# A change to a kernel

A Trainium2 kernel in raw Bass. Each change is traced through the code before it is run; then its result is given, and at the end why.

## The inputs

From the reference program:

~~~python
kernel_name = 'mk_perceiver_d1_seqx_r8_2c7224'
~~~

The reference program's inputs, by name, type and shape:

~~~text
x: float32 [64, 64, 128]
ctx_1024: float32 [64, 128, 128]
mask_Bx1x1xS2_ik0: int32 [64, 1, 1, 128]
L0_xattn_Wq: float32 [128, 128]
L0_xattn_bq: float32 [128]
L0_xattn_Wk: float32 [128, 128]
L0_xattn_bk: float32 [128]
L0_xattn_Wv: float32 [128, 128]
L0_xattn_bv: float32 [128]
L0_xattn_Wo: float32 [128, 128]
L0_xattn_bo: float32 [128]
L0_attn_Wq: float32 [128, 512]
L0_attn_Wk: float32 [128, 512]
L0_attn_Wv: float32 [128, 128]
L0_attn_Wg: float32 [128, 128]
L0_attn_Wgk1: float32 [128, 16]
L0_attn_Wgk2: float32 [16, 512]
L0_attn_bgk2: float32 [512]
L0_attn_Wo: float32 [128, 128]
L0_attn_gnw: float32 [32]
L0_ffn_router_w: float32 [128, 8]
L0_ffn_router_b: float32 [8]
L0_ffn_w1: float32 [8, 128, 1024]
L0_ffn_w2: float32 [8, 512, 128]
~~~

## The kernel

This version passes the check below. Parts that the changes do not touch are left out, as marked.

~~~python
from contextlib import ExitStack
import concourse.bass as bass
from concourse import mybir
F32 = mybir.dt.float32
BF16 = mybir.dt.bfloat16
I32 = mybir.dt.int32
ALU = mybir.AluOpType
ACT = mybir.ActivationFunctionType
AX = mybir.AxisListType
P = 128
B, SQ, D = 64, 64, 128
SK = 128
H, DH = 16, 8
EPS = 1e-5
SCALE = DH ** -0.5
MASKED = -1000000000.0
NT = B * SQ // P
NU = 4
ROW = 2 * D + 2
VW = 32
def cross_attention(nc, rows, xres, ident, wts, slots, later, x, ctx_in, mask, Wq, bq, Wk, bk, Wv, bv, Wo, bo, ident_in, heads_in):
    x_t = x.rearrange("(n b) s d -> n (b s) d", b=2)
    ctx_t = ctx_in.rearrange("(n b) k d -> n k b d", b=2)
    mask_t = mask.rearrange("(n b) a c k -> n (a c) (b k)", b=2)
    with ExitStack() as ctx:
        def sb(name, shape, dt=F32):
            return ctx.enter_context(nc.sbuf_tensor(name, shape, dt))
        def psum(name):
            return ctx.enter_context(nc.psum_tensor(name, [P, 512], F32))
        def sem(name):
            return ctx.enter_context(nc.semaphore(name))
# ... lines 32 to 55 left out
        S = [psum("S0"), psum("S1")]
        PT = [psum("PT0"), psum("PT1")]
        TB = psum("TB")
        KO = psum("KO")
        VY = psum("VY")
        OB = psum("OB")
# ... lines 62 to 64 left out
        s = {n: sem(n) for n in (
            "stats_ready", "aggr_ready", "veps_ready", "rstd_ready", "xn_ready", "turned", "turned_out",
            "kv_ready", "kv_out", "q_ready", "q_out", "k_out", "q_spread", "mask_ready", "residual_ready", "logits_ready", "max_ready",
            "dif_ready", "prob_ready", "pt_ready", "pt_out", "pv_ready", "osum_ready", "o_turned", "rc_ready", "on_ready", "ot_ready",
            "ot_out", "y_ready", "x1_ready")}
        NCONST = 11
        block = ctx.enter_context(nc.Block())
        def run(eng, step, tail):
            for i in range(3):
                step(i, i % 2)
            with eng.Fori(3, NT - 3, 2) as i:
                step(i, 1)
                step(i + 1, 0)
            for i in range(NT - 3, NT):
                step(i, i % 2)
            tail(NT)
        def from_(i, k):
            return not isinstance(i, int) or i >= k
        def has(i, k):
            return not isinstance(i, int) or i + k < NT
        def half(i, p):
            return i // 2 if isinstance(i, int) else (i - p) // 2
# ... lines 87 to 91 left out
            def load(i, p):
                sp.dma_start(xres[:, bass.ds(i, 1), :], x_t[bass.ds(i, 1)].rearrange("n p d -> p n d")).then_inc(tile_in[p], 16)
                sp.dma_start(cin[:, p], ctx_t[bass.ds(i, 1)].rearrange("n k b d -> k (n b) d")).then_inc(tile_in[p], 16)
                if True:
                    sp.dma_start(mki[0:1, p, :], mask_t[bass.ds(i, 1)].rearrange("n a c -> (n a) c")).then_inc(tile_in[p], 16)
# ... lines 97 to 105 left out
        def _(pool):
# ... lines 107 to 111 left out
            nc.gpsimd.memset(pad[:, :], 0.0).then_inc(ones_set, 1)
            pool.wait_ge(ones_set, 5)
            nc.gpsimd.memset(pad[:, 2 * D:2 * D + 1].bitcast(I32), 1 << 20).then_inc(ones_set, 1)
            pool.wait_ge(ones_set, 6)
            pool.dma_start(slots.rearrange("(n p) w -> p n w", p=P),
                           pad[:, :].rearrange("p (a w) -> p a w", a=1).broadcast_to([P, slots.shape[0] // P, ROW])).then_inc(wts["cleared"], 16)
            pool.wait_ge(const_in, 16 * NCONST)
            def power(i, p):
                pool.wait_ge(s["veps_ready"], i + 1)
                nc.gpsimd.tensor_tensor(rstd[:, p:p + 1], veps[:, p:p + 1], halfs[:, :], ALU.pow).then_inc(s["rstd_ready"], 1)
            def prepare(i, p):
                pool.wait_ge(tile_in[p], 48 * (half(i, p) + 1))
                if from_(i, 2):
                    pool.wait_ge(s["logits_ready"], NU * (i - 1))
                pool.wait_ge(s["stats_ready"], i + 1)
                pool.wait_ge(s["xn_ready"], i + 1)
                nc.gpsimd.tensor_tensor(xres[:, bass.ds(i, 1), :], xres[:, bass.ds(i, 1), :],
                                        bor[:, :].rearrange("p (n d) -> p n d", n=1), ALU.add).then_inc(s["residual_ready"], 1)
                nc.gpsimd.tensor_scalar(mkb[:, p, :], mki[:, p, :], MASKED, None, ALU.mult).then_inc(s["mask_ready"], 1)
            def spread(i, p):
                pool.wait_ge(s["q_out"], i + 1)
                if from_(i, 2):
                    pool.wait_ge(s["logits_ready"], NU * (i - 1))
                for b in range(2):
                    nc.gpsimd.tensor_tensor(
                        qm[:, p, b, :, :],
                        qt[:, p, SQ * b:SQ * b + SQ].rearrange("p (a c) -> p a c", a=1).broadcast_to([P, H, SQ]),
                        heads[:, :].rearrange("p (c a) -> p c a", a=1).broadcast_to([P, H, SQ]),
                        ALU.mult).then_inc(s["q_spread"], 1)
            power(0, 0)
            prepare(0, 0)
            power(1, 1)
            prepare(1, 1)
            spread(0, 0)
            for i in range(2, 4):
                spread(i - 1, 1 - i % 2)
                power(i, i % 2)
                prepare(i, i % 2)
            with pool.Fori(4, NT - 1, 2) as i:
                for p in range(2):
                    spread(i + p - 1, 1 - p)
                    power(i + p, p)
                    prepare(i + p, p)
            spread(NT - 1, 1)
        @block.scalar
        def _(act):
            for dst, src in ((bqc[:, :], bq.rearrange("(p a) -> p a", a=1)), (bkc[:, :], bk.rearrange("(p a) -> p a", a=1)),
                             (bvr[:, :], bv.rearrange("(a n) -> a n", a=1).broadcast_to([P, P])),
                             (bor[:, :], bo.rearrange("(a n) -> a n", a=1).broadcast_to([P, D]))):
                act.dma_start(dst, src).then_inc(const_in, 16)
            wo_v = Wo.rearrange("(j t d) n -> t j d n", j=8, t=2)
            for t in range(2):
                act.dma_start(wo2[:, t, :], wo_v[t]).then_inc(const_in, 16)
            act.preload_act_table_set("natural_log_exp_and_others")
            for dst, src in later:
                act.dma_start(dst, src).then_inc(wts["loaded"], 16)
            def exp(i, u):
                n = NU * i + u
                act.wait_ge(s["dif_ready"], n + 1)
                if from_(i, 1):
                    act.wait_ge(s["pt_ready"], n - 3)
                nc.scalar.activation(prob[:, u, :], dif[:, u, :], ACT.Exp).then_inc(s["prob_ready"], 1)
            def evacuate(i, u):
                n = NU * i + u
                act.wait_ge(s["pt_ready"], n + 1)
                if from_(i, 1):
                    act.wait_ge(s["pv_ready"], n - 3)
                nc.scalar.activation(pts[:, u, :], PT[u % 2][:, :], ACT.Copy).then_inc(s["pt_out"], 1)
            def turned_out(i, p):
                act.wait_ge(s["turned"], i + 1)
                if from_(i, 2):
                    act.wait_ge(s["q_ready"], i - 1)
                nc.scalar.activation(xt[:, p, :], TB[:, 0:384], ACT.Copy).then_inc(s["turned_out"], 1)
            def k_out(i, p):
                act.wait_ge(s["kv_ready"], i + 1)
                if from_(i, 2):
                    act.wait_ge(s["logits_ready"], NU * (i - 1))
                nc.scalar.activation(kt[:, p, :], KO[:, 0:256], ACT.Identity, bias=bkc[:, :]).then_inc(s["k_out"], 1)
            def q_out(i, p):
                act.wait_ge(s["q_ready"], i + 1)
                if from_(i, 2):
                    act.wait_ge(s["q_spread"], 2 * (i - 1))
                nc.scalar.activation(qt[:, p, :], TB[:, 384:512], ACT.Identity, bias=bqc[:, :]).then_inc(s["q_out"], 1)
            def ot_out(i):
                act.wait_ge(s["ot_ready"], i + 1)
                if from_(i, 1):
                    act.wait_ge(s["y_ready"], i)
                nc.scalar.activation(ot[:, :, :, :], KO[0:64, 256:512].rearrange("p (b t q) -> p t b q", b=2, t=2),
                                     ACT.Copy).then_inc(s["ot_out"], 1)
            def o_out(i):
                act.wait_ge(s["pv_ready"], NU * (i + 1))
                if from_(i, 1):
                    act.wait_ge(s["o_turned"], i)
                nc.scalar.activation(osum[:, :], OB[:, :], ACT.Copy).then_inc(s["osum_ready"], 1)
            def step(i, p):
                if from_(i, 1):
                    exp(i - 1, 3)
                    evacuate(i - 1, 2)
                if has(i, 1):
                    turned_out(i + 1, 1 - p)
                if from_(i, 2):
                    ot_out(i - 2)
                exp(i, 0)
                if from_(i, 1):
                    evacuate(i - 1, 3)
                if has(i, 1):
                    q_out(i + 1, 1 - p)
                exp(i, 1)
                if has(i, 1):
                    k_out(i + 1, 1 - p)
                evacuate(i, 0)
                if from_(i, 1):
                    o_out(i - 1)
                exp(i, 2)
                evacuate(i, 1)
            def tail(i):
                exp(i - 1, 3)
                evacuate(i - 1, 2)
                ot_out(i - 2)
                evacuate(i - 1, 3)
                o_out(i - 1)
                ot_out(i - 1)
            turned_out(0, 0)
            k_out(0, 0)
            q_out(0, 0)
            run(act, step, tail)
        @block.vector
        def _(dve):
            def unit(i, u):
                n = NU * i + u
                lg = S[u % 2][:, :].rearrange("p (c k) -> p c k", k=SK)
                dve.wait_ge(s["logits_ready"], n + 1)
                nc.vector.tensor_reduce(mx[:, u % 2, :], lg, AX.X, ALU.max).then_inc(s["max_ready"], 1)
                dve.wait_ge(s["max_ready"], n + 1)
                if from_(i, 1):
                    dve.wait_ge(s["prob_ready"], n - 3)
                nc.vector.tensor_tensor(dif[:, u, :].rearrange("p (c k) -> p c k", k=SK), lg,
                                        mx[:, u % 2, :].rearrange("p (c a) -> p c a", a=1).broadcast_to([P, 4, SK]),
                                        ALU.subtract).then_inc(s["dif_ready"], 1)
            def norm(i, p):
                dve.wait_ge(tile_in[p], 48 * (half(i, p) + 1))
                xin = xres[:, bass.ds(i, 1), :]
                nc.vector.bn_stats(stats[:, p, :], xin.rearrange("p n d -> p (n d)")).then_inc(s["stats_ready"], 1)
                dve.wait_ge(s["stats_ready"], i + 1)
            def aggregate(i, p):
                nc.vector.bn_aggr(aggr[:, p, :], stats[:, p, :]).then_inc(s["aggr_ready"], 1)
                dve.wait_ge(s["aggr_ready"], i + 1)
                nc.vector.tensor_scalar(veps[:, p:p + 1], aggr[:, p, 1:2], EPS, None, ALU.add).then_inc(s["veps_ready"], 1)
            def scale(i, p):
                dve.wait_ge(s["rstd_ready"], i + 1)
                if from_(i, 2):
                    dve.wait_ge(s["turned"], i - 1)
                nc.vector.tensor_scalar(xn[:, p, :].rearrange("p (n d) -> p n d", n=1), xres[:, bass.ds(i, 1), :],
                                        aggr[:, p, 0:1], rstd[:, p:p + 1], ALU.subtract, ALU.mult).then_inc(s["xn_ready"], 1)
            def kv_out(i, p):
                dve.wait_ge(s["kv_ready"], i + 1)
                if from_(i, 2):
                    dve.wait_ge(s["pv_ready"], NU * (i - 1))
                for b in range(2):
                    nc.vector.tensor_tensor(vx[:, p, b, :, 0:16],
                                            VY[:, P * b:P * b + P].rearrange("p (j w) -> p j w", j=8),
                                            bvr[:, :].rearrange("p (j w) -> p j w", j=8), ALU.add).then_inc(s["kv_out"], 1)
            def divide(i):
                dve.wait_ge(s["o_turned"], i + 1)
                if from_(i, 1):
                    dve.wait_ge(s["ot_ready"], i)
                nc.vector.reciprocal(rc[:, :].rearrange("p (b u j) -> p b u j", b=2, j=2), o_ps[:, :, :, :, 16]).then_inc(s["rc_ready"], 1)
                dve.wait_ge(s["rc_ready"], i + 1)
                for t in range(2):
                    r = slice(64 * t, 64 * t + 64)
                    for b in range(2):
                        nc.vector.tensor_tensor(on[r, b, :].rearrange("p (u j d) -> p u j d", u=NU, j=2), o_ps[r, b, :, :, 8 * t:8 * t + 8],
                                                rc[r, 8 * b:8 * b + 8].rearrange("p (u j a) -> p u j a", j=2, a=1).broadcast_to([64, NU, 2, 8]),
                                                ALU.mult).then_inc(s["on_ready"], 1)
            def add(i):
                dve.wait_ge(s["y_ready"], i + 1)
                dve.wait_ge(s["residual_ready"], i + 1)
                nc.vector.tensor_tensor(xres[:, bass.ds(i, 1), :], VY[:, 256:384].rearrange("p (n d) -> p n d", n=1),
                                        xres[:, bass.ds(i, 1), :], ALU.add).then_inc(s["x1_ready"], 1)
            def step(i, p):
                unit(i, 0)
                if has(i, 2):
                    norm(i + 2, p)
                unit(i, 1)
                if has(i, 1):
                    kv_out(i + 1, 1 - p)
                unit(i, 2)
                if has(i, 2):
                    aggregate(i + 2, p)
                if from_(i, 2):
                    add(i - 2)
                if has(i, 2):
                    scale(i + 2, p)
                unit(i, 3)
                if from_(i, 1):
                    divide(i - 1)
            def tail(i):
                add(i - 2)
                divide(i - 1)
                add(i - 1)
            dve.wait_ge(const_in, 16 * NCONST)
            dve.wait_ge(ones_set, 4)
            for i in range(2):
                norm(i, i)
                aggregate(i, i)
                scale(i, i)
            kv_out(0, 0)
            run(dve, step, tail)
        @block.tensor
        def _(pe):
            def logits(i, u, p):
                n = NU * i + u
                if u == 0:
                    pe.wait_ge(s["q_spread"], 2 * (i + 1))
                    pe.wait_ge(s["k_out"], i + 1)
                    pe.wait_ge(s["mask_ready"], i + 1)
                if from_(i, 1) or u >= 2:
                    pe.wait_ge(s["dif_ready"], n - 1)
                nc.tensor.matmul(S[u % 2][:, :], onesb[:, :],
                                 mkb[:, p, :].rearrange("p (b a k) -> p b a k", b=2, a=1).broadcast_to([P, 2, 2, SK]),
                                 start=True, stop=False)
                for b in range(2):
                    for jj in range(2):
                        c = (2 * b + jj) * SK
                        last = nc.tensor.matmul(S[u % 2][:, c:c + SK],
                                                qm[:, p, b, 4 * u + 2 * jj:4 * u + 2 * jj + 2, :].rearrange("p c q -> p (c q)"),
                                                kt[:, p, SK * b:SK * b + SK], start=False, stop=(b == 1 and jj == 1))
                last.then_inc(s["logits_ready"], 1)
            def turn_prob(i, u):
                n = NU * i + u
                pe.wait_ge(s["prob_ready"], n + 1)
                if from_(i, 1) or u >= 2:
                    pe.wait_ge(s["pt_out"], n - 1)
                for c in range(4):
                    last = nc.tensor.transpose(PT[u % 2][:, c * P:c * P + P], prob[:, u, c * P:c * P + P], ident[:, :])
                last.then_inc(s["pt_ready"], 1)
            def values(i, u, p):
                n = NU * i + u
                pe.wait_ge(s["pt_out"], n + 1)
                if u == 0:
                    pe.wait_ge(s["kv_out"], 2 * (i + 1))
                if u == 0 and from_(i, 1):
                    pe.wait_ge(s["on_ready"], 4 * i)
                for b in range(2):
                    for jj in range(2):
                        k = 2 * b + jj
                        last = nc.tensor.matmul(OB[32 * k:32 * k + 32, u * P:u * P + P], vx[:, p, b, 2 * u + jj, :],
                                                pts[:, u, k * P:k * P + P], start=True, stop=True, tile_position=(0, 32 * k))
                last.then_inc(s["pv_ready"], 1)
            def turn_sums(i):
                pe.wait_ge(s["osum_ready"], i + 1)
                for u in range(NU):
                    last = nc.tensor.transpose(OB[:, u * P:u * P + P], osum[:, u * P:u * P + P], ident[:, :])
                last.then_inc(s["o_turned"], 1)
            def turn(i, p):
                pe.wait_ge(s["xn_ready"], i + 1)
                pe.wait_ge(tile_in[p], 48 * (half(i, p) + 1))
                if from_(i, 1):
                    pe.wait_ge(s["q_out"], i)
                for b in range(2):
                    nc.tensor.transpose(TB[:, b * P:b * P + P], cin[:, p, b, :], ident[:, :])
                nc.tensor.transpose(TB[:, 256:384], xn[:, p, :], ident[:, :]).then_inc(s["turned"], 1)
            def keys_values(i, p):
                pe.wait_ge(s["turned_out"], i + 1)
                if from_(i, 1):
                    pe.wait_ge(s["kv_out"], 2 * i)
                    pe.wait_ge(s["k_out"], i)
                if from_(i, 3):
                    pe.wait_ge(s["ot_out"], i - 2)
                if from_(i, 4):
                    pe.wait_ge(s["x1_ready"], i - 3)
                nc.tensor.matmul(KO[:, 0:256], wk[:, :], xt[:, p, 0:256], start=True, stop=True)
                for b in range(2):
                    last = nc.tensor.matmul(VY[:, b * P:b * P + P], xt[:, p, b * P:b * P + P], wv[:, :],
                                            start=True, stop=True)
                last.then_inc(s["kv_ready"], 1)
            def queries(i, p):
                pe.wait_ge(s["turned_out"], i + 1)
                nc.tensor.matmul(TB[:, 384:512], wq[:, :], xt[:, p, 256:384], start=True, stop=True).then_inc(s["q_ready"], 1)
            def output_divided(i):
                pe.wait_ge(s["on_ready"], 4 * (i + 1))
                pe.wait_ge(s["k_out"], (i + 3) if has(i, 2) else NT)
            def turn_output(i):
                for b in range(2):
                    last = nc.tensor.transpose(KO[0:64, 256 + b * P:384 + b * P], on[:, b, :], ident[:, :])
                last.then_inc(s["ot_ready"], 1)
            def project(i):
                pe.wait_ge(s["ot_out"], i + 1)
                pe.wait_ge(s["kv_out"], 2 * (i + 4) if has(i, 3) else 2 * NT)
                for t in range(2):
                    last = nc.tensor.matmul(VY[:, 256:384], ot[:, t, :, :].rearrange("p b q -> p (b q)"), wo2[:, t, :],
                                            start=(t == 0), stop=(t == 1))
                last.then_inc(s["y_ready"], 1)
            def step(i, p):
                logits(i, 0, p)
                if from_(i, 2):
                    output_divided(i - 2)
                if from_(i, 1):
                    turn_prob(i - 1, 2)
                if from_(i, 2):
                    turn_output(i - 2)
                if from_(i, 1):
                    values(i - 1, 0, 1 - p)
                if has(i, 1):
                    turn(i + 1, 1 - p)
                logits(i, 1, p)
                if from_(i, 1):
                    turn_prob(i - 1, 3)
                    values(i - 1, 1, 1 - p)
                if has(i, 1):
                    queries(i + 1, 1 - p)
                    keys_values(i + 1, 1 - p)
                if from_(i, 1):
                    values(i - 1, 2, 1 - p)
                logits(i, 2, p)
                turn_prob(i, 0)
                if from_(i, 1):
                    values(i - 1, 3, 1 - p)
                if from_(i, 2):
                    project(i - 2)
                logits(i, 3, p)
                turn_prob(i, 1)
                if from_(i, 1):
                    turn_sums(i - 1)
            def tail(i):
                output_divided(i - 2)
                turn_prob(i - 1, 2)
                turn_output(i - 2)
                values(i - 1, 0, 1)
                values(i - 1, 1, 1)
                turn_prob(i - 1, 3)
                values(i - 1, 2, 1)
                project(i - 2)
                values(i - 1, 3, 1)
                turn_sums(i - 1)
                output_divided(i - 1)
                turn_output(i - 1)
                project(i - 1)
            pe.wait_ge(const_in, 16 * NCONST)
            pe.wait_ge(ones_set, 4)
            turn(0, 0)
            keys_values(0, 0)
            queries(0, 0)
            run(pe, step, tail)
def linear_attention(nc, xres, ident, wts):
    HG, DK, DV, LR = 4, 128, 32, 16
    NB = B * SQ // 512
    T4 = 512 // P
    with ExitStack() as ctx:
        def sb(name, shape, dt=F32):
            return ctx.enter_context(nc.sbuf_tensor(name, shape, dt))
        def psum(name):
            return ctx.enter_context(nc.psum_tensor(name, [P, 512], F32))
        def sem(name):
            return ctx.enter_context(nc.semaphore(name))
# ... lines 467 to 482 left out
        Z, Q, K, A, O, T, U, V = (psum("g" + n) for n in "ZQKAOTUV")
# ... lines 484 to 489 left out
        NSET = 7
        block = ctx.enter_context(nc.Block())
        def run(eng, step, tail):
            for c in range(3):
                step(c)
            with eng.Fori(3, NB - 2, 1) as c:
                step(c)
            step(NB - 2)
            step(NB - 1)
            tail(NB)
        def from_(c, k):
            return c >= k if isinstance(c, int) else k <= 3
        def has(c, k):
            return c + k < NB if isinstance(c, int) else k <= 2
        def cols(t, c):
            return t[:, bass.ds(c, 1), :].rearrange("p a n -> p (a n)")
        @block.gpsimd
        def _(pool):
# ... lines 508 to 513 left out
            def keep(c):
                pool.wait_ge(s["turned_out"], c + 1)
                nc.gpsimd.tensor_copy(cols(xt, c), xs[:, :]).then_inc(s["x_kept"], 1)
            def power(c):
                pool.wait_ge(s["veps_ready"], c + 1)
                nc.gpsimd.tensor_tensor(rstd[:, :], veps[:, :], halfs[:, 0:T4], ALU.pow).then_inc(s["rstd_ready"], 1)
            def total(n, par):
                pool.wait_ge(s["log_ready"], n + 1)
                nc.gpsimd.tensor_tensor(neg[:, par, :], neg[:, par, :], mag[:, par, :], ALU.add).then_inc(s["tot_ready"], 1)
            def gate_total(c):
                pool.wait_ge(s["glog_ready"], c + 1)
                nc.gpsimd.tensor_tensor(gneg[:, :], gneg[:, :], gmag[:, :], ALU.add).then_inc(s["gsum_ready"], 1)
            def rms_power(c):
                pool.wait_ge(s["meps_ready"], c + 1)
                nc.gpsimd.tensor_tensor(rms[:, :], meps[:, :], halfs[:, :], ALU.pow).then_inc(s["rms_ready"], 1)
            def step(c):
                for h in range(HG):
                    if h == 3 and from_(c, 1):
                        rms_power(c - 1)
                    if h == 0 or has(c, 1):
                        total(HG * c + h + 3, (h + 1) % 2)
                    if h == 0 and has(c, 1):
                        keep(c + 1)
                    if h == 1 and has(c, 2):
                        power(c + 2)
                    if h == 2 and has(c, 1):
                        gate_total(c + 1)
            power(0)
            power(1)
            keep(0)
            gate_total(0)
# ... lines 545 to 548 left out
        def _(act):
            def turned_out(c):
                act.wait_ge(s["turned"], c + 1)
                if from_(c, 1):
                    act.wait_ge(s["v_ready"], c)
                    act.wait_ge(s["x_kept"], c)
                nc.scalar.activation(xs[:, :], T[:, :], ACT.Copy).then_inc(s["turned_out"], 1)
            def low_out(c):
                act.wait_ge(s["low_ready"], c + 1)
                nc.scalar.activation(low[0:LR, bass.ds(c, 1), :].rearrange("p a n -> p (a n)"), T[0:LR, :], ACT.Copy).then_inc(s["low_out"], 1)
            def v_out(c):
                act.wait_ge(s["v_ready"], c + 1)
                nc.scalar.activation(val[:, bass.ds(c, 1), :, :].rearrange("p a t n -> p (a t n)"), V[:, :], ACT.Copy).then_inc(s["v_out"], 1)
            def front(n, par):
                act.wait_ge(s["z_ready"], n + 1)
                if not isinstance(n, int) or n >= 2:
                    act.wait_ge(s["cum_ready"], n - 1)
                nc.scalar.activation(neg[:, par, :], Z[:, :], ACT.Relu, scale=-1.0)
                nc.scalar.activation(mag[:, par, :], Z[:, :], ACT.Abs).then_inc(s["mag_ready"], 1)
                act.wait_ge(s["mag_ready"], n + 1)
                nc.scalar.activation(mag[:, par, :], mag[:, par, :], ACT.Exp, scale=-1.0).then_inc(s["exp_ready"], 1)
                act.wait_ge(s["exp_ready"], n + 1)
                nc.scalar.activation(mag[:, par, :], mag[:, par, :], ACT.Ln, bias=1.0).then_inc(s["log_ready"], 1)
            def back(n, par):
                act.wait_ge(s["cum_ready"], n + 1)
                if not isinstance(n, int) or n >= 2:
                    act.wait_ge(s["ki_ready"], n - 1)
                nc.scalar.activation(decay[:, par, :], cum[:, par, :], ACT.Exp, scale=-1.0 / 16).then_inc(s["decay_ready"], 1)
                nc.scalar.activation(grow[:, par, :], cum[:, par, :], ACT.Exp, scale=1.0 / 16).then_inc(s["grow_ready"], 1)
            def gate_front(c):
                act.wait_ge(s["gate_ready"], c + 1)
                if from_(c, 1):
                    act.wait_ge(s["silu_ready"], c)
                nc.scalar.activation(gneg[:, :], T[:, :], ACT.Relu, scale=-1.0)
                nc.scalar.activation(gmag[:, :], T[:, :], ACT.Abs).then_inc(s["gmag_ready"], 1)
                act.wait_ge(s["gmag_ready"], c + 1)
                nc.scalar.activation(gmag[:, :], gmag[:, :], ACT.Exp, scale=-1.0).then_inc(s["gexp_ready"], 1)
                act.wait_ge(s["gexp_ready"], c + 1)
                nc.scalar.activation(gmag[:, :], gmag[:, :], ACT.Ln, bias=1.0).then_inc(s["glog_ready"], 1)
            def gate_sigmoid(c):
                act.wait_ge(s["gsum_ready"], c + 1)
                nc.scalar.activation(gneg[:, :], gneg[:, :], ACT.Exp, scale=-1.0).then_inc(s["gsig_ready"], 1)
            def o_out(c):
                act.wait_ge(s["o_ready"], HG * (c + 1))
                if from_(c, 1):
                    act.wait_ge(s["ot_ready"], c)
                    act.wait_ge(s["ms_ready"], c)
                nc.scalar.activation(on[:, :], O[:, :], ACT.Copy).then_inc(s["o_out"], 1)
                act.wait_ge(s["o_out"], c + 1)
                nc.scalar.activation(sq[:, :], on[:, :], ACT.Square).then_inc(s["sq_ready"], 1)
            def step(c):
                for h in range(HG):
                    n = HG * c + h
                    if h == 1 and has(c, 1):
                        low_out(c + 1)
                    if h == 3 and has(c, 1):
                        v_out(c + 1)
                    if h < 3 or has(c, 1):
                        back(n + 1, (h + 1) % 2)
                    if h == 0 and has(c, 1):
                        turned_out(c + 1)
                    if h == 2 and from_(c, 1):
                        o_out(c - 1)
                    if h == 0 or has(c, 1):
                        front(n + 3, (h + 1) % 2)
                    if h == 2 and has(c, 1):
                        gate_front(c + 1)
                    if h == 3 and has(c, 1):
                        gate_sigmoid(c + 1)
            turned_out(0)
# ... lines 619 to 628 left out
        def _(dve):
            def norm(c):
                for t in range(T4):
                    last = nc.vector.bn_stats(stats[:, t, :], xres[:, bass.ds(c * T4 + t, 1), :].rearrange("p n d -> p (n d)"))
                last.then_inc(s["stats_ready"], 1)
                dve.wait_ge(s["stats_ready"], c + 1)
            def aggregate(c):
                for t in range(T4):
                    last = nc.vector.bn_aggr(aggr[:, t, :], stats[:, t, :])
                last.then_inc(s["aggr_ready"], 1)
                dve.wait_ge(s["aggr_ready"], c + 1)
                nc.vector.tensor_scalar(veps[:, :], aggr[:, :, 1], EPS, None, ALU.add).then_inc(s["veps_ready"], 1)
            def unit(n, par, c):
                dve.wait_ge(s["decay_ready"], n + 1)
                dve.wait_ge(s["q_ready"], n + 1)
                if not isinstance(n, int) or n >= 2:
                    dve.wait_ge(s["a_ready"], n - 1)
                nc.vector.scalar_tensor_tensor(out=qg[:, par, :], in0=Q[:, :], scalar=DK ** -0.5, in1=decay[:, par, :],
                                               op0=ALU.mult, op1=ALU.mult).then_inc(s["qg_ready"], 1)
                dve.wait_ge(s["grow_ready"], n + 1)
                dve.wait_ge(s["k_ready"], n + 1)
                if not isinstance(n, int) or n >= 1:
                    dve.wait_ge(s["a_ready"], n)
                if not isinstance(n, int) or n >= 3:
                    dve.wait_ge(s["o_ready"], n - 2)
                nc.vector.tensor_tensor(ki[:, par, :], K[:, :], grow[:, par, :], ALU.mult).then_inc(s["ki_ready"], 1)
            def scan(n, par):
                dve.wait_ge(s["tot_ready"], n + 1)
                if not isinstance(n, int) or n >= 2:
                    dve.wait_ge(s["grow_ready"], n - 1)
                nc.vector.tensor_tensor_scan(cum[:, par, :], reset[:, :], neg[:, par, :], 0.0, ALU.mult, ALU.add).then_inc(s["cum_ready"], 1)
            def mask(n, par):
                nc.vector.copy_predicated(am[:, par, :].rearrange("p (t i) -> p t i", t=T4),
                                          wts["causal"][:, :].rearrange("p (a i) -> p a i", a=1).broadcast_to([P, T4, P]),
                                          A[:, :].rearrange("p (t i) -> p t i", t=T4)).then_inc(s["am_ready"], 1)
            def make_silu(c):
                dve.wait_ge(s["gsig_ready"], c + 1)
                nc.vector.tensor_tensor(cols(silu, c), T[:, :], gneg[:, :], ALU.mult).then_inc(s["silu_ready"], 1)
            def mean_square(c):
                dve.wait_ge(s["sq_ready"], c + 1)
                nc.vector.tensor_reduce(ms[:, :], sq[:, :].rearrange("p (a v) -> p a v", v=DV), AX.X, ALU.add).then_inc(s["ms_ready"], 1)
                dve.wait_ge(s["ms_ready"], c + 1)
                nc.vector.tensor_scalar(meps[:, :], ms[:, :], 1.0 / DV, EPS, ALU.mult, ALU.add).then_inc(s["meps_ready"], 1)
            def over_rms(c):
                dve.wait_ge(s["rms_ready"], c + 1)
                nc.vector.tensor_tensor(on[:, :].rearrange("p (a v) -> p a v", v=DV), on[:, :].rearrange("p (a v) -> p a v", v=DV),
                                        rms[:, :].rearrange("p (a b) -> p a b", b=1).broadcast_to([P, 16, DV]),
                                        ALU.mult).then_inc(s["on_ready"], 1)
            def gate(c):
                dve.wait_ge(s["ot_ready"], c + 1)
                dve.wait_ge(s["silu_ready"], c + 1)
                if from_(c, 1):
                    dve.wait_ge(s["y_ready"], c)
                nc.vector.scalar_tensor_tensor(out=og[:, :], in0=U[:, :], scalar=wts["gnw"][:, :], in1=cols(silu, c),
                                               op0=ALU.mult, op1=ALU.mult).then_inc(s["og_ready"], 1)
            def add(c):
                dve.wait_ge(s["y_ready"], c + 1)
                xb = xres[:, bass.ds(c * T4, T4), :]
                nc.vector.tensor_tensor(xb, V[:, :].rearrange("p (t n) -> p t n", t=T4), xb, ALU.add).then_inc(s["x2_ready"], 1)
            def scale(c):
                dve.wait_ge(s["rstd_ready"], c + 1)
                if from_(c, 1):
                    dve.wait_ge(s["turned"], c)
                for t in range(T4):
                    last = nc.vector.tensor_scalar(xn[:, t:t + 1, :], xres[:, bass.ds(c * T4 + t, 1), :],
                                                   aggr[:, t, 0:1], rstd[:, t:t + 1], ALU.subtract, ALU.mult)
                last.then_inc(s["xn_ready"], 1)
            def step(c):
                for h in range(HG):
                    n = HG * c + h
                    if h < 3 or has(c, 1):
                        scan(n + 1, (h + 1) % 2)
                    unit(n, h % 2, c)
                    if h > 0 or from_(c, 1):
                        mask(n - 1, (h + 1) % 2)
                    if h == 0 and from_(c, 2):
                        over_rms(c - 2)
                    if h == 2 and from_(c, 2):
                        gate(c - 2)
                    if h == 0 and has(c, 2):
                        norm(c + 2)
                    if h == 1 and has(c, 2):
                        aggregate(c + 2)
                    if h == 2:
                        if has(c, 2):
                            scale(c + 2)
                        if from_(c, 1):
                            mean_square(c - 1)
                    if h == 3:
                        if has(c, 1):
                            make_silu(c + 1)
                        if from_(c, 2):
                            add(c - 2)
            def tail(c):
                dve.wait_ge(s["a_ready"], HG * c)
                dve.wait_ge(s["o_ready"], HG * c - 2)
                mask(HG * c - 1, 1)
                over_rms(c - 2)
                gate(c - 2)
                mean_square(c - 1)
                add(c - 2)
                over_rms(c - 1)
                gate(c - 1)
                add(c - 1)
            dve.wait_ge(s["set_up"], NSET)
            dve.wait_ge(wts["loaded"], wts["nload"])
            for c in range(2):
                norm(c)
                aggregate(c)
                scale(c)
            make_silu(0)
# ... lines 740 to 742 left out
        def _(pe):
            def turn(c):
                pe.wait_ge(s["xn_ready"], c + 1)
                if from_(c, 1):
                    pe.wait_ge(s["silu_ready"], c)
                for t in range(T4):
                    last = nc.tensor.transpose(T[:, t * P:t * P + P], xn[:, t, :], ident[:, :])
                last.then_inc(s["turned"], 1)
            def gate_low_rank(c):
                pe.wait_ge(s["turned_out"], c + 1)
                nc.tensor.matmul(T[0:LR, :], wts["wgk1"][:, :], xs[:, :], start=True, stop=True).then_inc(s["low_ready"], 1)
            def gate_values(c):
                pe.wait_ge(s["low_out"], c + 1)
                nc.tensor.matmul(T[:, :], wts["wg"][:, :], xs[:, :], start=True, stop=True).then_inc(s["gate_ready"], 1)
                if from_(c, 4) or not isinstance(c, int):
                    pe.wait_ge(s["x2_ready"], c - 3)
                if from_(c, 1):
                    pe.wait_ge(s["v_out"], c)
                for t in range(T4):
                    last = nc.tensor.matmul(V[:, t * P:t * P + P], xs[:, t * P:t * P + P], wts["wv"][:, :], start=True, stop=True)
                last.then_inc(s["v_ready"], 1)
            def log_gates(c, h):
                nc.tensor.matmul(Z[:, :], wts["wgk2"][:, h * P:h * P + P], cols(low, c), start=True, stop=True).then_inc(s["z_ready"], 1)
            def queries(n, c, h):
                if h == 0:
                    pe.wait_ge(s["x_kept"], c + 1)
                if not isinstance(n, int) or n >= 1:
                    pe.wait_ge(s["qg_ready"], n)
                nc.tensor.matmul(Q[:, :], wts["wq"][:, h * P:h * P + P], cols(xt, c), start=True, stop=True).then_inc(s["q_ready"], 1)
            def keys(n, c, h):
                if not isinstance(n, int) or n >= 1:
                    pe.wait_ge(s["ki_ready"], n)
                if h == 0 or has(c, 1):
                    pe.wait_ge(s["mag_ready"], n + 3)
                    if h == 1:
                        pe.wait_ge(s["low_out"], c + 2)
                nc.tensor.matmul(K[:, :], wts["wk"][:, h * P:h * P + P], cols(xt, c), start=True, stop=True).then_inc(s["k_ready"], 1)
            def products(n, par):
                pe.wait_ge(s["ki_ready"], n + 1)
                if not isinstance(n, int) or n >= 1:
                    pe.wait_ge(s["am_ready"], n)
                for t in range(T4):
                    r = slice(t * P, t * P + P)
                    last = nc.tensor.matmul(A[:, r], ki[:, par, r], qg[:, par, r], start=True, stop=True)
                last.then_inc(s["a_ready"], 1)
            def outputs(n, par, c, h):
                pe.wait_ge(s["am_ready"], n + 1)
                if h == 0 and from_(c, 1):
                    pe.wait_ge(s["o_out"], c)
                for t in range(T4):
                    last = nc.tensor.matmul(O[:, t * P + h * DV:t * P + h * DV + DV], am[:, par, t * P:t * P + P],
                                            val[:, bass.ds(c, 1), t, h * DV:h * DV + DV].rearrange("p a v -> p (a v)"),
                                            start=True, stop=True)
                last.then_inc(s["o_ready"], 1)
            def turn_output(c):
                pe.wait_ge(s["on_ready"], c + 1)
                if from_(c, 1):
                    pe.wait_ge(s["og_ready"], c)
                for t in range(T4):
                    last = nc.tensor.transpose(U[:, t * P:t * P + P], on[:, t * P:t * P + P], ident[:, :])
                last.then_inc(s["ot_ready"], 1)
            def project(c):
                pe.wait_ge(s["og_ready"], c + 1)
                pe.wait_ge(s["v_out"], c + 4 if not isinstance(c, int) or c + 4 < NB else NB)
                if isinstance(c, int) and c >= NB - 2:
                    pe.wait_ge(s["x2_ready"], c)
                for t in range(T4):
                    last = nc.tensor.matmul(V[:, t * P:t * P + P], og[:, t * P:t * P + P], wts["wo"][:, :], start=True, stop=True)
                last.then_inc(s["y_ready"], 1)
            def step(c):
                for h in range(HG):
                    n = HG * c + h
                    queries(n, c, h)
                    if h > 0 or from_(c, 1):
                        products(n - 1, (h + 1) % 2)
                    if h == 0 and has(c, 1):
                        turn(c + 1)
                    keys(n, c, h)
                    if h == 0:
                        log_gates(c, 3)
                    elif has(c, 1):
                        log_gates(c + 1, h - 1)
                    if h > 1:
                        outputs(n - 2, h % 2, c, h - 2)
                    elif from_(c, 1):
                        outputs(n - 2, h % 2, c - 1, h + 2)
                    if h == 0 and has(c, 1):
                        gate_low_rank(c + 1)
                    if h == 1 and has(c, 1):
                        gate_values(c + 1)
                    if h == 3 and from_(c, 2):
                        project(c - 2)
                    if h == 1 and from_(c, 2):
                        turn_output(c - 2)
            def tail(c):
                products(HG * c - 1, 1)
                outputs(HG * c - 2, 0, c - 1, 2)
                outputs(HG * c - 1, 1, c - 1, 3)
                turn_output(c - 2)
                project(c - 2)
                turn_output(c - 1)
                project(c - 1)
# ... lines 845 to 856 left out
def experts(nc, rows, xres, ident, wts, slots, out):
    NE, F = 8, 512
    NS = (B * SQ + NE * (P - 1)) // P
    FC = F // P
    DEEP = 6
# ... lines 862 to 864 left out
    with ExitStack() as ctx:
        def sb(name, shape, dt=F32):
            return ctx.enter_context(nc.sbuf_tensor(name, shape, dt))
        def psum(name):
            return ctx.enter_context(nc.psum_tensor(name, [P, 512], F32))
        def sem(name):
            return ctx.enter_context(nc.semaphore(name))
# ... lines 872 to 888 left out
        XT, AT, Y, LG = psum("eXT"), psum("eAT"), psum("eY"), psum("eLG")
        HA, HG = [psum("eHA0"), psum("eHA1")], [psum("eHG0"), psum("eHG1")]
# ... lines 891 to 897 left out
        def run(eng, step, tail):
            for j in range(DEEP):
                step(j, j, 0)
            with eng.Fori(1, (NS - 1) // DEEP, 1) as r:
                for b in range(DEEP):
                    step(r * DEEP + b, b, r)
            for j in range(NS - (NS - 1) % DEEP - 1, NS):
                step(j, j % DEEP, j // DEEP)
            tail(NS)
        def from_(j, k):
            return j >= k if isinstance(j, int) else True
        def has(j, k):
            return j + k < NS if isinstance(j, int) else True
        @block.sync
        def _(sp):
            def load(j, b, r):
                if from_(j, DEEP):
                    sp.wait_ge(stored[b], 16 * r)
                sp.dma_start(sx[:, b, :], slot_rows[bass.ds(j, 1)].rearrange("n p w -> (n p) w")).then_inc(sx_in[b], 16)
            sp.wait_ge(s["scattered"], 16 * NT)
            run(sp, load, lambda j: None)
# ... lines 919 to 936 left out
            def store(j, b, r):
                pool.wait_ge(s["fin_ready"], j + 1)
                pool.sem_inc(s["passed"], 1)
                nc.gpsimd.indirect_dma_start(
                    out=out_rows, out_offset=bass.IndirectOffsetOnAxis(ap=sx[:, b, 2 * D:2 * D + 1].bitcast(I32), axis=0),
                    in_=fin[:, b, :], in_offset=None, bounds_check=last_token, oob_is_err=False).then_inc(stored[b], 16)
            def all_stored(j):
                for b in range(DEEP):
                    pool.wait_ge(stored[b], 16 * ((NS - b + DEEP - 1) // DEEP))
# ... lines 946 to 956 left out
            def turned_out(j, p):
                act.wait_ge(s["sx_turned"], j + 1)
                if from_(j, 2):
                    act.wait_ge(s["h_ready"], j - 1)
                nc.scalar.activation(sxt[:, p, :], XT[:, 0:P], ACT.Copy).then_inc(s["sx_out"], 1)
            def silu(j, p):
                act.wait_ge(s["h_ready"], j + 1)
                if from_(j, 2):
                    act.wait_ge(s["act_ready"], j - 1)
                nc.scalar.activation(act_a[:, p, :], HA[p][:, :], ACT.Silu).then_inc(s["silu_ready"], 1)
            def at_out(j, p):
                act.wait_ge(s["at_ready"], j + 1)
                if from_(j, 2):
                    act.wait_ge(s["y_ready"], j - 1)
                nc.scalar.activation(act_t[:, p, :, :], AT[:, :].rearrange("p (c k) -> p c k", c=FC), ACT.Copy).then_inc(s["at_out"], 1)
            def step(j, b, r):
                p = b % 2
                if has(j, 1):
                    turned_out(j + 1, 1 - p)
                if from_(j, 1):
                    at_out(j - 1, 1 - p)
                silu(j, p)
# ... lines 979 to 981 left out
        def _(dve):
            for c in range(NB):
# ... lines 984 to 990 left out
                dve.wait_ge(s["aggr_ready"], c + 1)
                nc.vector.tensor_scalar(veps[:, :], aggr[:, :, 1], EPS, None, ALU.add).then_inc(s["veps_ready"], 1)
                dve.wait_ge(s["rstd_ready"], c + 1)
                for t in range(T4):
# ... lines 995 to 998 left out
            def then(ins):
                done[0] += 1
                ins.then_inc(s["chain"], 1)
                dve.wait_ge(s["chain"], done[0])
            def over(ap, shape):
                return ap.broadcast_to(shape)
# ... lines 1005 to 1041 left out
            def gate(j, p):
                dve.wait_ge(s["silu_ready"], j + 1)
                if from_(j, 2):
                    dve.wait_ge(s["at_ready"], j - 1)
                nc.vector.tensor_tensor(act_h[:, p, :], HG[p][:, :], act_a[:, p, :], ALU.mult).then_inc(s["act_ready"], 1)
            def finish(j, b, r):
                dve.wait_ge(s["y_ready"], j + 1)
                dve.wait_ge(sx_in[b], 16 * (r + 1))
                if from_(j, DEEP):
                    dve.wait_ge(stored[b], 16 * r)
                nc.vector.scalar_tensor_tensor(out=fin[:, b, :], in0=Y[:, 0:D], scalar=sx[:, b, 2 * D + 1:2 * D + 2],
                                               in1=sx[:, b, D:2 * D], op0=ALU.mult, op1=ALU.add).then_inc(s["fin_ready"], 1)
            def step(j, b, r):
                if from_(j, 2):
                    finish(j - 2, (b - 2) % DEEP, r if b >= 2 else r - 1)
                gate(j, b % 2)
            def tail(j):
                finish(j - 2, (NS - 2) % DEEP, (NS - 2) // DEEP)
                finish(j - 1, (NS - 1) % DEEP, (NS - 1) // DEEP)
# ... lines 1061 to 1078 left out
            nc.tensor.matmul(LG[:, 0:256], wts["before"][:, :], hot[:, :, :].rearrange("p t e -> p (t e)"), start=True, stop=True)
# ... lines 1080 to 1082 left out
            def turn(j, b, r):
                pe.wait_ge(sx_in[b], 16 * (r + 1))
                if from_(j, 1):
                    pe.wait_ge(s["sx_out"], j)
                nc.tensor.transpose(XT[:, 0:P], sx[:, b, 0:D], ident[:, :]).then_inc(s["sx_turned"], 1)
            def up(j, p):
                e = pe.value_load(whoi[0:1, bass.ds(j, 1)], min_val=0, max_val=NE - 1)
                pe.wait_ge(s["sx_out"], j + 1)
                if from_(j, 2):
                    pe.wait_ge(s["act_ready"], j - 1)
                nc.tensor.matmul(HA[p][:, :], sxt[:, p, :], wts["w1"][:, bass.ds(e, 1), 0:F].rearrange("p a f -> p (a f)"),
                                 start=True, stop=True)
                nc.tensor.matmul(HG[p][:, :], sxt[:, p, :], wts["w1"][:, bass.ds(e, 1), F:2 * F].rearrange("p a f -> p (a f)"),
                                 start=True, stop=True).then_inc(s["h_ready"], 1)
            def turn_act(j, p):
                pe.wait_ge(s["act_ready"], j + 1)
                if from_(j, 1):
                    pe.wait_ge(s["at_out"], j)
                for f in range(FC):
                    last = nc.tensor.transpose(AT[:, f * P:f * P + P], act_h[:, p, f * P:f * P + P], ident[:, :])
                last.then_inc(s["at_ready"], 1)
            def down(j, p):
                e = pe.value_load(whoi[0:1, bass.ds(j, 1)], min_val=0, max_val=NE - 1)
                pe.wait_ge(s["at_out"], j + 1)
                if from_(j, 1):
                    pe.wait_ge(s["fin_ready"], j)
                for f in range(FC):
                    last = nc.tensor.matmul(Y[:, 0:D], act_t[:, p, f, :], wts["w2"][:, bass.ds(e, 1), f, :].rearrange("p a n -> p (a n)"),
                                            start=(f == 0), stop=(f == FC - 1))
                last.then_inc(s["y_ready"], 1)
            def step(j, b, r):
                p = b % 2
                if has(j, 1):
                    turn(j + 1, (b + 1) % DEEP, r if b < DEEP - 1 else r + 1)
                up(j, p)
                if from_(j, 1):
                    turn_act(j - 1, 1 - p)
                if from_(j, 2):
                    down(j - 2, p)
            def tail(j):
                down(j - 2, (NS - 2) % 2)
                turn_act(j - 1, (NS - 1) % 2)
                down(j - 1, (NS - 1) % 2)
            turn(0, 0, 0)
            run(pe, step, tail)
def layer(nc, t, out):
    NE, F = 8, 512
    NS = (B * SQ + NE * (P - 1)) // P
    slots = nc.dram_tensor("slots", (NS * P, ROW), F32).ap()
    with ExitStack() as ctx:
        def sb(name, shape, dt=F32):
            return ctx.enter_context(nc.sbuf_tensor(name, shape, dt))
# ... lines 1135 to 1141 left out
               "before": sb("before", [P, P]), "all": sb("all", [P, P]), "tiles": sb("tiles", [P, NS]),
# ... lines 1143 to 1151 left out
        wts["loaded"] = ctx.enter_context(nc.semaphore("weights_loaded"))
        wts["cleared"] = ctx.enter_context(nc.semaphore("slots_cleared"))
# ... lines 1154 to 1158 left out
def kernel(**inputs):
# ... lines 1160 to 1177 left out
    for n, a in arrays.items():
        feeds[f"in_{n}_dram"] = a
        t[n] = nc.dram_tensor(f"in_{n}_dram", a.shape, mybir.dt.from_np(a.dtype), kind="ExternalInput").ap()
    out = nc.dram_tensor("out_0_dram", (B, SQ, D), F32, kind="ExternalOutput").ap()
# ... lines 1182 to 1184 left out
~~~

## The check

Each version is built for the chip and then run in the instruction-level simulator with its race detector on. The run must end, and the outputs must be finite and agree with the reference within bounds. A version can fail by a data race, a semaphore race, a deadlock, NaN or inf, wrong values, a read of memory that it has not written, or a refusal by the build. The simulator fills memory that was never written with NaN and refuses most reads of bytes that still belong to an earlier tile.

## Change 1, to the kernel above

~~~diff
--- before.py
+++ after.py
@@ -133,24 +133,24 @@
                 if from_(i, 2):
                     pool.wait_ge(s["logits_ready"], NU * (i - 1))
                 for b in range(2):
+                    if b and from_(i, 1) and has(i, 1):
+                        power(i + 1, 1 - p)
                     nc.gpsimd.tensor_tensor(
                         qm[:, p, b, :, :],
                         qt[:, p, SQ * b:SQ * b + SQ].rearrange("p (a c) -> p a c", a=1).broadcast_to([P, H, SQ]),
                         heads[:, :].rearrange("p (c a) -> p c a", a=1).broadcast_to([P, H, SQ]),
                         ALU.mult).then_inc(s["q_spread"], 1)
             power(0, 0)
+            power(1, 1)
             prepare(0, 0)
-            power(1, 1)
             prepare(1, 1)
             spread(0, 0)
             for i in range(2, 4):
                 spread(i - 1, 1 - i % 2)
-                power(i, i % 2)
                 prepare(i, i % 2)
             with pool.Fori(4, NT - 1, 2) as i:
                 for p in range(2):
                     spread(i + p - 1, 1 - p)
-                    power(i + p, p)
                     prepare(i + p, p)
             spread(NT - 1, 1)
         @block.scalar
@@ -209,11 +209,11 @@
                     evacuate(i - 1, 2)
                 if has(i, 1):
                     turned_out(i + 1, 1 - p)
+                exp(i, 0)
+                if from_(i, 1):
+                    evacuate(i - 1, 3)
                 if from_(i, 2):
                     ot_out(i - 2)
-                exp(i, 0)
-                if from_(i, 1):
-                    evacuate(i - 1, 3)
                 if has(i, 1):
                     q_out(i + 1, 1 - p)
                 exp(i, 1)
@@ -293,18 +293,18 @@
                 if has(i, 2):
                     norm(i + 2, p)
                 unit(i, 1)
+                if has(i, 2):
+                    aggregate(i + 2, p)
                 if has(i, 1):
                     kv_out(i + 1, 1 - p)
                 unit(i, 2)
                 if has(i, 2):
-                    aggregate(i + 2, p)
+                    scale(i + 2, p)
+                unit(i, 3)
+                if from_(i, 1):
+                    divide(i - 1)
                 if from_(i, 2):
                     add(i - 2)
-                if has(i, 2):
-                    scale(i + 2, p)
-                unit(i, 3)
-                if from_(i, 1):
-                    divide(i - 1)
             def tail(i):
                 add(i - 2)
                 divide(i - 1)
@@ -404,17 +404,16 @@
                 last.then_inc(s["y_ready"], 1)
             def step(i, p):
                 logits(i, 0, p)
-                if from_(i, 2):
-                    output_divided(i - 2)
                 if from_(i, 1):
                     turn_prob(i - 1, 2)
-                if from_(i, 2):
-                    turn_output(i - 2)
-                if from_(i, 1):
                     values(i - 1, 0, 1 - p)
                 if has(i, 1):
                     turn(i + 1, 1 - p)
+                if from_(i, 2):
+                    output_divided(i - 2)
                 logits(i, 1, p)
+                if from_(i, 2):
+                    turn_output(i - 2)
                 if from_(i, 1):
                     turn_prob(i - 1, 3)
                     values(i - 1, 1, 1 - p)
@@ -427,9 +426,9 @@
                 turn_prob(i, 0)
                 if from_(i, 1):
                     values(i - 1, 3, 1 - p)
+                logits(i, 3, p)
                 if from_(i, 2):
                     project(i - 2)
-                logits(i, 3, p)
                 turn_prob(i, 1)
                 if from_(i, 1):
                     turn_sums(i - 1)
~~~

### Trace

1. Hunks in order.
- Pool: `power(i + 1, 1 - p)` moves inside `spread`, between its two halves; `power(1, 1)` goes ahead of `prepare(0, 0)`. Touches `rstd`, `veps_ready`, `rstd_ready`, `q_spread`.
- Scalar: `ot_out(i - 2)` goes after `exp(i, 0)` and `evacuate(i - 1, 3)`. Touches bank KO, `ot`, `ot_out`.
- Vector: `aggregate` goes before `kv_out`; `scale` follows unit 2; `divide(i - 1)` now precedes `add(i - 2)`. Touches `aggr`, `rstd`, OB, VY, `on_ready`, `x1_ready`.
- Tensor: `output_divided` goes after `turn`, `turn_output` after `logits(i, 1, p)`, `project` after `logits(i, 3, p)`. Touches KO and VY. The tails are unchanged.

2. Pool trip count, NT = 4096/128 = 32. Powers 0 and 1 come first. `spread(0, 0)` adds none, since `from_(0, 1)` is false. `spread(1, 1)` gives power(2, 0) and `spread(2, 0)` power(3, 1). The Fori over 4, 6, ..., 30 gives power(i, 0) and power(i+1, 1), ending with 31. `spread(31, 1)` has `has(31, 1)` false. Thirty-two powers, one each, with slots matching parity.

3. Can the new wait close a cycle? Tile 10: second half of spread(9) waits for `veps_ready` 11, which comes from vector step 8, after unit(8, 1). That unit needs logits(8, 1), hence spread(8), already issued. Vector step 8 then holds `scale(10)` for `rstd_ready` 11; power(10) needs q_out(9), from queries(9) in tensor step 8, ahead of logits(8, 2). No edge returns to unit(8, 3). At the start, power(1) needs veps 2, and the vector side needs only rstd 1 to get there. The pool side advances.

4. Is `rstd` slot reuse ordered? power(i) awaits `veps_ready` i+1, which the vector queue produces after scale(i-2). The Trainium skill states strict FIFO for that queue, so the earlier read precedes the signal.

5. KO, tensor step 10: `output_divided(8)` waits `on_ready` 36 and `k_out` 11, so k_out(10) has read KO before turn_output(8) writes. ot_out(8) on the scalar queue needs that transpose. exp(10, 0) and evacuate(9, 3) ahead of it need logits(10, 0) and turn_prob(9, 3), both ahead of `keys_values(11)`, which waits `ot_out` 9. KO is guarded and no cycle appears.

6. VY columns 256:384: add(i) reads what project(i) wrote. Who keeps project(i+1) from overwriting early? Middle trip, step 10: project(8) follows keys_values(11), whose `pe.wait_ge(s["x1_ready"], i - 3)` requires 8, so add(7) is finished. First trips: keys_values(4) in step 3 requires `x1_ready` 1, so add(0) precedes project(1). Both hold.

7. Last step, 31: no `keys_values`, since `has(31, 1)` is false. project(29) follows logits(31, 3), which waits `dif_ready` 126, meaning unit(31, 1). On the vector queue that is after add(28) of step 30. Ordered.

8. Tail: what orders project(30) after add(29)? Vector step 31 now ends unit(31, 3), divide(30), add(29). Tensor tail: `output_divided(30)` waits `on_ready` 124, reached by divide(30), now issued before add(29). `values(31, 0, 1)` waits the same 124. The remaining tail waits up to project(30) are `prob_ready` through 128, `pt_out`, `ot_out` 31, `kv_out` 64 and `k_out` 32. None depends on an instruction after divide(30) on the vector queue. Only `x1_ready` 30 would show add(29) finished, and the tensor queue never waits on it there.

9. Could the other side close it? add(29) waits `y_ready` 30 and `residual_ready` 30. Neither holds back project(30). In the old order add(29) preceded divide(30), so `on_ready` 124 carried the fact; the diff removes that edge. Thus add(29) reads VY[:, 256:384] while project(30) writes the same bytes, with nothing ordering them. The pair also shares a bank, which the Trainium skill calls a PSUM collision if simultaneous.

10. Does project(31) repeat it? It needs `on_ready` 128 from divide(31), after add(30) in the vector tail, so that pair is ordered.

11. Forecast: the run should reach its end without a wait cycle in the printed code, but the unordered write of project(30) against the read of add(29) should be reported as a data race. Intervening tensor and scalar work may hide wrong values on a given schedule, yet the missing ordering remains.

Verdict before the run: it fails with a data race (chance of passing: 6 in 100).

### Result

The version failed with a data race.

~~~text
PsumBankConflict: PSUM bank conflict (core 0): PE WRITE(VY) and the earlier DVE READ(VY) both use PSUM bank 6, partitions 0-31, and nothing orders them: the earlier instruction is DVE instruction #633 and engine PE is only synchronized with DVE instructions through #632.
Prior Instruction I-1067 : DVE TensorTensor wait:S[residual_ready]>=30 out=[dt.float32@rows_set+7610:[[8256, 128], [1, 128]]] in=[dt.float32@VY_set+256:[[512, 128], [1, 128]], dt.float32@rows_set+7610:[[8256, 128], [1, 128]]] op=AluOpType.add  update:S[x1_ready]++1
Current Instruction I-1928 :  PE Matmult wait:S[kv_out]>=64 out=[dt.float32@VY_set+256:[[512, 128], [1, 128]]] in=[dt.float32@wo2_set:[[256, 64], [1, 128]], dt.float32@ot_set:[[256, 64], [1, 128]]] start_tensor_calc=True stop_tensor_calc=False tile_size=(64, 128) tile_position=(0, 0) 
~~~

## Why change 1 failed

Another version passed the same check. Against the failing version:

~~~diff
--- before.py
+++ after.py
@@ -398,6 +398,8 @@
             def project(i):
                 pe.wait_ge(s["ot_out"], i + 1)
                 pe.wait_ge(s["kv_out"], 2 * (i + 4) if has(i, 3) else 2 * NT)
+                if not has(i, 2):
+                    pe.wait_ge(s["x1_ready"], i)
                 for t in range(2):
                     last = nc.tensor.matmul(VY[:, 256:384], ot[:, t, :, :].rearrange("p b q -> p (b q)"), wo2[:, t, :],
                                             start=(t == 0), stop=(t == 1))
~~~

The pair is `project(30)` against `add(29)`. The named DVE add waits `residual_ready` 30, so it is `add(29)`, reading `VY[:, 256:384]`. The PE matmul with `start_tensor_calc=True` writes those columns. Its wait `kv_out>=64` fits the late projects, and the position just after DVE #632 fits `project(30)`.

In the tail, `output_divided(30)` waits `on_ready` 4*(30+1) = 124, signalled by the last multiply of `divide(30)`. In vector step 31 the change puts `divide(i - 1)` before `add(i - 2)`, so 124 arrives while `add(29)` is still to come. No later tensor wait up to `project(30)` needs `x1_ready` 30. In the earlier kernel `add(29)` stood ahead of `divide(30)`, so `on_ready` 124 implied it. In the loop `keys_values` waits `x1_ready`, but the last call, `keys_values(31)`, waits only for 28.

The rule, from the message and the Trainium skill's PSUM page, is that a PE write and a DVE read of one bank and quadrant must be ordered.

The added lines `if not has(i, 2):` and `pe.wait_ge(s["x1_ready"], i)` make `project(30)` wait for 30, hence for `add(29)`. That is a cure. For `project(31)` the new wait for 31 only repeats what `on_ready` 128 gives.

By the skill a chip has no arbitration: an overlap raises `PSUM_COLLISION` and can corrupt the read, and a late read takes overwritten sums. How often that would occur is not run.

The trace in hindsight. The forecast was right. Steps 8 and 9 decided it: on_ready 124 now comes from `divide(30)` ahead of `add(29)`, and no other tail wait up to `project(30)` carries `x1_ready` 30. The message agrees, with PE synchronized through DVE #632 and the add at #633.

Step 6's loop guards, step 7's `dif_ready` 126 and step 10's `on_ready` 128 recount correctly. The repaired version adds no wait for `project(29)`, and its pass supports step 7 in the checker. That pass also settles there the doubts in steps 3 to 5 about a wait cycle, `rstd` and KO.

Step 1's mention of OB for `divide` rests on the left-out definition of `o_ps`.

To carry over. When a consumer is moved behind another instruction whose semaphore a later PSUM writer waits on, check whether that semaphore had been proving the consumer finished. Recount the tail separately, where the loop's own guard may no longer be issued.
